# A change to a kernel

A Trainium2 kernel in Tile for eight cores. Each change is traced through the code before it is run; then its result is given, and at the end why.

## The inputs

From the reference program:

~~~python
kernel_name = 'mk_macaron_d1_jaxref_r8_7b8864'
_drawn_inputs = setup_float32
def setup_float32(seed: int=0):
    np.random.seed(seed)
    _w = jnp.asarray
    def _L0_attn_setup():
        import jax, jax.numpy as jnp
        import numpy as np
        B, S, E, H, G = (2, 256, 256, 16, 4)
        D = E // H
        key = jax.random.key(0)
        ks = jax.random.split(key, 7)
        scale = 1.0 / np.sqrt(E)
        x = jax.random.normal(ks[0], (B, S, E), dtype=jnp.float32)
        Wq = jax.random.normal(ks[1], (H, E, D), dtype=jnp.float32) * scale
        bq = jax.random.normal(ks[2], (H, D), dtype=jnp.float32) * 0.02
        Wk = jax.random.normal(ks[3], (G, E, D), dtype=jnp.float32) * scale
        bk = jax.random.normal(ks[4], (G, D), dtype=jnp.float32) * 0.02
        Wv = jax.random.normal(ks[5], (G, E, D), dtype=jnp.float32) * scale
        bv = jax.random.normal(ks[6], (G, D), dtype=jnp.float32) * 0.02
        return {'x': x, 'Wq': Wq, 'bq': bq, 'Wk': Wk, 'bk': bk, 'Wv': Wv, 'bv': bv}
    _L0_attn_in = _L0_attn_setup()
    def _L0_ffn_setup():
        import jax, jax.numpy as jnp
        import numpy as np
        H, I, E = (256, 512, 8)
        B, S = (2, 256)
        key = jax.random.key(0)
        ks = jax.random.split(key, 5)
        scale = 0.02
        return {'hidden_states': jax.random.normal(ks[0], (B, S, H), dtype=jnp.float32), 'router_w': jax.random.normal(ks[1], (H, E), dtype=jnp.float32) * scale, 'gate_w': jax.random.normal(ks[2], (E, H, I), dtype=jnp.float32) * scale, 'up_w': jax.random.normal(ks[3], (E, H, I), dtype=jnp.float32) * scale, 'down_w': jax.random.normal(ks[4], (E, I, H), dtype=jnp.float32) * scale}
    _L0_ffn_in = _L0_ffn_setup()
    _d = {'L0_attn_x': _L0_attn_in['x'], 'L0_attn_Wq': _L0_attn_in['Wq'], 'L0_attn_bq': _L0_attn_in['bq'], 'L0_attn_Wk': _L0_attn_in['Wk'], 'L0_attn_bk': _L0_attn_in['bk'], 'L0_attn_Wv': _L0_attn_in['Wv'], 'L0_attn_bv': _L0_attn_in['bv'], 'L0_ffn_router_w': _L0_ffn_in['router_w'], 'L0_ffn_gate_w': _L0_ffn_in['gate_w'], 'L0_ffn_up_w': _L0_ffn_in['up_w'], 'L0_ffn_down_w': _L0_ffn_in['down_w']}
    _x0 = _d['L0_attn_x']
    _d['L0_attn_x'] = jax.random.normal(jax.random.fold_in(jax.random.key(0), 1), (8, 256, 256), dtype=_x0.dtype)
    del _x0
    return _d
def setup_float32(seed=0):
    import zlib
    import numpy as np
    out = dict(_drawn_inputs(seed))
    spreads = {}
    factors = {'L0_attn_bq': 8.0,
     'L0_attn_bk': 8.0,
     'L0_ffn_router_w': 4.376,
     'L0_ffn_gate_w': 4.08,
     'L0_ffn_up_w': 4.045,
     'L0_ffn_down_w': 4.043}
    for name, (base, spread) in spreads.items():
        noise = np.random.default_rng([zlib.crc32(name.encode()), seed]).standard_normal(out[name].shape)
        drawn = base * np.exp(spread * noise) if base else spread * noise
        out[name] = jnp.asarray(drawn.astype(out[name].dtype))
    for name, factor in factors.items():
        out[name] = (out[name] * factor).astype(out[name].dtype)
    return out
def setup_inputs():
    return {k: jnp.asarray(v).astype(jnp.bfloat16) for k, v in setup_float32(0).items()}
~~~

## The kernel

This version passes the check below. Parts that the changes do not touch are left out, as marked.

~~~python
import concourse.bass as bass
from concourse import mybir
from concourse.libnrt import ArmIdentity, get_dma_mask_from_physical
from concourse.replica_groups import get_hbm_peer
F32 = mybir.dt.float32
F16 = mybir.dt.float16
BF = mybir.dt.bfloat16
U32 = mybir.dt.uint32
I32 = mybir.dt.int32
A = mybir.AluOpType
ACT = mybir.ActivationFunctionType
AX = mybir.AxisListType
# ... lines 13 to 18 stand in the diff
    half = ("hbm", None, None)
    return {
        "L0_attn_x": (("core_a", "core_b", "hbm"), None, None),
        "L0_ffn_gate_w": half,
        "L0_ffn_up_w": half,
        "L0_ffn_down_w": half,
    }
def kernel(tc, ins, outs):
# ... lines 27 to 29 left out
    with tc.sbuf_pool(name="w", bufs=1) as wp, tc.sbuf_pool(name="s", bufs=2) as sp, tc.psum_pool(
        name="ps", bufs=4
    ) as pp:
        def pa(dt=F32, n=512, name="pa"):
            return pp.tile([P, n], dt, name=name, tag="pa", bufs=4)
        def pl(k, name="pl"):
            return pp.tile([P, 512], F32, name=name, tag=f"pl{k}", bufs=1)
        x0 = wp.tile([P, 2, 256], BF, name="x0")
# ... lines 38 to 40 left out
        gate = [wp.tile([P, 4, 2, 512], BF, name=f"gate{k}") for k in range(2)]
        up = [wp.tile([P, 4, 2, 512], BF, name=f"up{k}") for k in range(2)]
        down = [wp.tile([P, 4, 4, 256], BF, name=f"down{k}") for k in range(2)]
        sync_dep = mybir.DependencyInfo(mybir.DependencyClass.Sync, mybir.DependencyReason.DATA)
        loads = []
        def load(out, in_):
            d = nc.sync.dma_start(out=out, in_=in_)
            if len(loads) >= DEPTH:
                tc.add_manual_dep(d.ins, loads[-DEPTH].ins.name, sync_dep, reason="pace")
            loads.append(d)
        for i in range(4):
            load(gate[0][:, i], ins["L0_ffn_gate_w"][i].rearrange("(p j) i -> p j i", j=2))
            load(up[0][:, i], ins["L0_ffn_up_w"][i].rearrange("(p j) i -> p j i", j=2))
            load(down[0][:, i], ins["L0_ffn_down_w"][i].rearrange("(c p) h -> p c h", p=P))
# ... lines 55 to 64 left out
        zer = wp.tile([P, 512], F16, name="zer")
        nc.vector.memset(zer[:], 0.0)
        mones = wp.tile([P, P], BF, name="mones")
        nc.vector.memset(mones[:], -1.0 / 256.0)
        ones16 = wp.tile([P, 256], F16, name="ones16")
# ... lines 70 to 75 stand in the diff
            t = wp.tile([P, P], dt, name=name)
            nc.gpsimd.affine_select(
                out=t[:], in_=onesf[:], pattern=[[-1, P]], compare_op=A.is_equal, fill=0.0, base=0, channel_multiplier=1
            )
            return t
        idb = diag(BF, "idb")
        tri = wp.tile([P, P], F16, name="tri")
        nc.gpsimd.affine_select(
            out=tri[:], in_=onesf[:], pattern=[[1, P]], compare_op=A.is_gt, fill=0.0, base=0, channel_multiplier=-1
        )
        iota8 = wp.tile([P, NE], F32, name="iota8")
        nc.gpsimd.iota(
            iota8[:], pattern=[[1, NE]], base=0, channel_multiplier=0, allow_small_or_imprecise_dtypes=True
        )
        off8 = wp.tile([P, NE], F16, name="off8")
        nc.gpsimd.iota(
            off8[:], pattern=[[2, NE]], base=0, channel_multiplier=0, allow_small_or_imprecise_dtypes=True
        )
        iota_l = wp.tile([P, 12, CAP], F16, name="iota_l")
        for lo, n in ((0, 8), (8, 4)):
# ... lines 96 to 104 left out
        iota = wp.tile([P, NE, CAP], F16, name="iota")
        nc.gpsimd.tensor_copy(out=iota[:], in_=iota_l[:, bass.ds(nc.gpsimd.snap((pid_pool % 2) * 4), NE)])
        id16 = diag(F16, "id16")
        idf = diag(F32, "idf")
# ... lines 109 to 129 left out
        vau = wp.tile([P, 2, 4, 17], F16, name="vau")
        nc.gpsimd.memset(vau[:], 1.0)
# ... lines 132 to 137 left out
        rwf = wp.tile([P, 2, NE], F32, name="rwf")
        rwh = wp.tile([P, 2, NE], BF, name="rwh")
        rwl = wp.tile([P, 2, NE], BF, name="rwl")
        def prepare_router():
            ncs_ps = pa(name="ncs_ps")
            for j in range(2):
                nc.tensor.matmul(ncs_ps[:, 0:NE], lhsT=mones[:], rhs=rwb[:, j], start=j == 0, stop=j == 1)
            nc.vector.tensor_tensor(
                out=rwf[:], in0=rwb[:], in1=ncs_ps[:, 0:NE].unsqueeze(1).to_broadcast([P, 2, NE]), op=A.add
            )
# ... lines 148 to 159 stand in the diff
                nc.vector.bn_aggr(out=self.mv[:, t], in_=self.st[:, t])
            def stats(self, x, t):
                self.bn(x, t)
                self.aggr(t)
# ... lines 164 to 169 stand in the diff
                    op0=A.subtract, op1=A.mult,
                )
        def warm(wm, n, cols=512):
# ... lines 173 to 188 stand in the diff
                ps = ps or pa(name="rt_ps")
                self.lg[lo] = ps[:, 0 : n * NE].rearrange("p (t e) -> p t e", t=n)
                self.cd[lo] = ps[:, 256 : 256 + n * NE].rearrange("p (t e) -> p t e", t=n)
            def transpose(self, t, ps, on_act):
                v = ps[:].bitcast(self.xdt)[:, 0:256].rearrange("p (j n) -> p j n", j=2)
                for j in range(2):
                    nc.tensor.transpose(v[:, j], self.x[:, t, bass.ds(j, P, step=2)], self.ident[:])
                if on_act:
                    nc.scalar.copy(out=self.xT[:, t], in_=v)
                else:
                    nc.vector.tensor_copy(out=self.xT[:, t], in_=v)
            def logits(self, lo, hi):
                terms = [(j, rw) for j in range(2) for rw in self.rws]
                for t in range(lo, hi):
                    for i, (j, rw) in enumerate(terms):
                        nc.tensor.matmul(
                            self.lg[lo][:, t - lo], lhsT=self.xT[:, t, j], rhs=rw[:, j], start=i == 0,
                            stop=i == len(terms) - 1,
                        )
            def pick(self, lo, hi):
                for t in range(lo, hi):
                    nc.vector.max(out=self.m8[:, t], in_=self.lg[lo][:, t - lo])
                for t in range(lo, hi):
                    nc.vector.max_index(out=self.ix[:, t], in_max=self.m8[:, t], in_values=self.lg[lo][:, t - lo])
                nc.vector.tensor_tensor(
                    out=self.oh[:, lo:hi], in0=iota8[:].unsqueeze(1).to_broadcast([P, hi - lo, NE]),
                    in1=self.ix[:, lo:hi, 0:1].to_broadcast([P, hi - lo, NE]), op=A.is_equal,
                )
            def rank(self, lo, hi):
# ... lines 218 to 224 stand in the diff
                nc.vector.tensor_tensor(out=self.cj[:, lo:hi], in0=self.cd[lo], in1=self.oh[:, lo:hi], op=A.mult)
# ... lines 226 to 241 stand in the diff
                    if j in act:
# ... lines 243 to 253 stand in the diff
                    nc.vector.tensor_copy(out=self.dT[:, t], in_=v)
            def prob(self):
                mlg = sp.tile([P, 2], F32, name="mlg")
                nc.vector.tensor_tensor(out=mlg[:], in0=self.m8[:, :, 0], in1=self.nrm.rstd[:], op=A.mult)
                th = sp.tile([P, 2], F32, name="th")
                nc.scalar.activation(out=th[:], in_=mlg[:], func=ACT.Tanh, scale=0.5)
                self.sc = sp.tile([P, 2], F32, name="sc")
                nc.vector.tensor_scalar(out=self.sc[:], in0=th[:], scalar1=1.0, scalar2=0.25, op0=A.add, op1=A.mult)
        def gate_up(i, src, col):
            gu_ps = pa(name="gu_ps")
            gu = gu_ps[:].rearrange("p (k m c) -> p k m c", k=2, m=4)
            for k, w in ((0, gate), (1, up)):
                for m in range(4):
                    for j in range(2):
                        nc.tensor.matmul(
                            gu[:, k, m], lhsT=w[i // 4][:, i % 4, j, m * P : (m + 1) * P],
                            rhs=src[:, j, col * CAP : (col + 1) * CAP], start=j == 0, stop=j == 1,
                        )
            sg = sp.tile([P, 4, CAP], F32, name="sg", bufs=3)
            nc.scalar.activation(out=sg[:], in_=gu[:, 0], func=ACT.Silu)
            h = sp.tile([P, 4, CAP], F16, name="h", bufs=8)
            nc.vector.tensor_tensor(out=h[:], in0=sg[:], in1=gu[:, 1], op=A.mult)
            return h
        def ffn_down(k, dst, on_act, pairs):
            y_ps = pl(k, name=f"y_ps{k}")
            for c in range(4):
                for r, i, h in pairs:
                    nc.tensor.matmul(
                        y_ps[CAP * r : CAP * (r + 1), 0:256], lhsT=h[:, c], rhs=down[i // 4][:, i % 4, c], start=c == 0,
                        stop=c == 3,
                    )
            if on_act:
# ... lines 286 to 291 stand in the diff
                for t in range(2):
                    nc.tensor.matmul(o_ps[t][:, 0:256], lhsT=rt.dT[:, t, k], rhs=y[:], start=k == 0, stop=k == 3)
            return o_ps
        def combine(rt, o_ps, xo, t):
            nc.vector.scalar_tensor_tensor(
                out=xo[:, t], in0=o_ps[t][:, 0:256], scalar=rt.sc[:, t : t + 1], in1=rt.x[:, t], op0=A.mult, op1=A.add
            )
        def first_ffn(x, xo):
            wm = pa(name="wm")
            warm(wm, 4)
            nrm = Norm()
            rt = Route(x, BF, idb, (rwh, rwl), nrm)
            rt.room(0, 2)
            for t in range(2):
                rt.transpose(t, pl(t, name="xT_ps"), True)
            nrm.stats(x, 0)
            prepare_router()
            nrm.stats(x, 1)
            nrm.scale(0, 2)
            nc.scalar.preload_act_table_set("silu_and_others")
            warm(wm, 2, 256)
            rt.logits(0, 2)
            warm(wm, 4, 256)
            rt.pick(0, 2)
            rt.rank(0, 2)
            warm(wm, 2)
            nrm.on_dve(x, 0)
            rt.codes(0, 2)
# ... lines 320 to 331 stand in the diff
            h1 = gate_up(1, xs[0], 1)
            h2 = gate_up(2, xs[0], 2)
            ffn_down(0, ys[0], True, [(0, 0, h0), (1, 1, h1)])
            g0 = gate_up(0, xr, 0)
            g1 = gate_up(1, xr, 1)
            g2 = gate_up(2, xr, 2)
            ffn_down(2, ys[2], False, [(0, 0, g0), (1, 1, g1)])
            to_peer((yr[0][:], ys[2][:], cc.sems[1]))
            rt.prob()
            g3 = gate_up(3, xr, 3)
            h3 = gate_up(3, xs[0], 3)
            rt.back(0, False)
            ffn_down(3, ys[3], True, [(0, 2, g2), (1, 3, g3)])
            to_peer((yr[1][:], ys[3][:], cc.sems[2]))
            nc.scalar.preload_act_table_set("natural_log_exp_and_others")
            ffn_down(1, ys[1], False, [(0, 2, h2), (1, 3, h3)])
            rt.back(1, False)
            for i in range(2):
                cc.wait_inc(cc.sems[1 + i], 16, acquire=[yr[i][:]])
            wm = pa(name="wm")
            warm(wm, 1)
            o_ps = unpermute(rt, [ys[0], ys[1], yr[0]], 0)
            warm(wm, 1)
            unpermute(rt, [yr[1]], 3, o_ps)
            return rt, o_ps
        class Wide:
# ... lines 358 to 364 stand in the diff
                    out=c[:], in0=self.rz[t][:], scalar1=1.0 / 60000.0, scalar2=512.0, op0=A.max, op1=A.min
                )
# ... lines 367 to 385 stand in the diff
            negm = wp.tile([P, P], F32, name="negm")
            nc.gpsimd.memset(negm[:], 0.0)
            nc.gpsimd.affine_select(
                out=negm[:], in_=negm[:], pattern=[[-1, P]], compare_op=A.is_ge, fill=-3e38, base=0, channel_multiplier=1
# ... lines 390 to 396 stand in the diff
                for t in range(2):
                    nrm.on_dve(x, t)
                for t in range(2):
                    tp = pa(F16, 1024, name="tp")
                    tv = tp[:, 0:256].rearrange("p (j n) -> p j n", j=2)
                    for j in range(2):
                        nc.tensor.transpose(tv[:, j], nrm.xn[:, t, bass.ds(j, P, step=2)], id16[:])
# ... lines 404 to 410 stand in the diff
                rt.logits(0, 2)
                rt.pick(0, 2)
                rt.prob()
                oh = sp.tile([P, 2, 12], F32, name="ohw")
                for t in range(2):
                    for lo, n in ((0, 8), (8, 4)):
                        nc.vector.tensor_scalar(
                            out=oh[:, t, lo : lo + n], in0=rt.oh[:, t, 0:n], scalar1=rt.sc[:, t : t + 1], scalar2=None,
                            op0=A.mult,
                        )
                w = sp.tile([P, 2, NE], F32, name="ww")
                for t in range(2):
                    nc.gpsimd.tensor_copy(out=w[:, t], in_=oh[:, t, bass.ds(nc.gpsimd.snap((pid_pool % 2) * 4), NE)])
                if acc is not x:
                    nc.vector.tensor_copy(out=acc[:], in_=x[:])
                for hf in range(2):
                    with tc.For_i(0, 4, 1) as i:
                        h = sp.tile([P, 4, 256], F16, name="wh")
                        for m in range(4):
                            gu = [pl(k, name="wgu") for k in range(2)]
# ... lines 431 to 436 left out
                            sg = sp.tile([P, 256], F32, name="wsg")
# ... lines 438 to 450 left out
            def attention():
                norm()
                with tc.For_i(0, 4, 1) as g:
# ... lines 454 to 458 left out
                    for n in range(2):
                        dst = kv[:, 256 + 16 * n : 272 + 16 * n]
                        nc.tensor.matmul(dst, lhsT=ones16[:, 0:P], rhs=bvr[:, bass.ds(g * 16, 16)], start=True, stop=False)
                        for j in range(2):
                            nc.tensor.matmul(
                                dst, lhsT=xnT[:, j, n * P : (n + 1) * P], rhs=wv[:, bass.ds(g, 1), j], start=False, stop=j == 1
# ... lines 465 to 469 left out
                    for t in range(4):
                        q_ps = pl(0, name="wq_ps")
                        for n in range(2):
                            dst = q_ps[0:16, n * P : (n + 1) * P]
                            nc.tensor.matmul(dst, lhsT=bq4[:, bass.ds(g, 1), 0:16], rhs=tsel[:, t], start=True, stop=False)
                            for j in range(2):
                                nc.tensor.matmul(
                                    dst, lhsT=wqc[:, bass.ds(g * 4 + t, 1), j], rhs=xnT[:, j, n * P : (n + 1) * P],
# ... lines 478 to 481 left out
                        for n in range(2):
# ... lines 483 to 510 left out
                            o_ps = pl(3, name="wo")
# ... lines 512 to 515 left out
                            cols = bass.ds(g * 64 + t * 16, 16)
# ... lines 517 to 524 left out
        def middle(rt1, o_ps, x, xo, rt2):
            nrm, nrm2 = Norm(), rt2.nrm
            wm = pa(name="wm")
# ... lines 528 to 545 left out
            def project(n):
                cols = slice(n * P, (n + 1) * P)
                ps = pa(name="kv_ps")
# ... lines 549 to 553 left out
                for t in range(4):
                    for j in range(2):
                        nc.tensor.matmul(
                            qv[n][:, t], lhsT=wq[:, j, t].rearrange("p g d -> p (g d)"), rhs=xnT[:, j, cols], start=False,
                            stop=t == 3 and j == 1,
                        )
                nc.tensor.matmul(kv[n][1], lhsT=ones16[:, 0:P], rhs=bvr[:], start=True, stop=False)
                for j in range(2):
                    nc.tensor.matmul(kv[n][1], lhsT=xnT[:, j, cols], rhs=wv[:, :, j], start=False, stop=j == 1)
# ... lines 563 to 568 left out
                k_block(0, n)
            def values(n):
                nc.vector.tensor_copy(out=vau[:, n, :, 0:16], in_=kv[n][1])
                for g in range(1, 4):
# ... lines 573 to 578 stand in the diff
                nc.tensor.matmul(
                    s[:], lhsT=kbd[:, g, kt * P : (kt + 1) * P], rhs=qT[:, qt].rearrange("p t n -> p (t n)"), start=True,
                    stop=True,
                )
            def soften(g, kt, qt):
                p = sp.tile([P, 4, P], F16, name="p", bufs=6)
                nc.scalar.activation(
                    out=p[:].rearrange("p t n -> p (t n)"), in_=sps[g, kt, qt][:], func=ACT.Exp, scale=0.25
                )
                return p
            def causal(p):
# ... lines 590 to 603 stand in the diff
            warm(wm, 4)
            combine(rt1, o_ps, x, 0)
            nrm.stats(x, 0)
            combine(rt1, o_ps, x, 1)
            nrm.scale(0, 1)
            nrm.on_dve(x, 0)
            nrm.stats(x, 1)
            turn(0)
            turned(0)
            nrm.scale(1, 2)
            warm(wm, 1)
            project(0)
            nrm.on_dve(x, 1)
            keys(0)
            nc.scalar.copy(out=qT[:, 0], in_=qv[0])
            warm(wm, 1, 256)
# ... lines 620 to 632 left out
            nc.scalar.copy(out=qT[:, 1], in_=qv[1])
# ... lines 634 to 641 left out
            pc = {0: soften(0, 1, 1)}
            causal(pc[0])
            score(0, 0, 1)
            attend0(1)
            pb = {0: soften(0, 0, 1)}
            score(1, 1, 1)
# ... lines 648 to 658 stand in the diff
                if g == 3:
                    rt2.pick(0, 1)
                if g < 3:
                    score(g + 1, 1, 1)
                attend1(g - 1)
                pb[g] = soften(g, 0, 1)
# ... lines 665 to 726 stand in the diff
        x3 = wp.tile([P, 2, 256], BF, name="x3")
        xr = wp.tile([P, 2, 256], F16, name="xr")
        yr = [wp.tile([P, 256], F16, name=f"yr{i}") for i in range(2)]
        ev = [wp.tile([P, 8, 256], BF, name=f"ev{t}") for t in range(2)]
        root = {(a.node_id_4, a.logical): a.pa for a in (ArmIdentity(k, n=512) for k in range(512)) if a.logical % 8 == 0}
        with tc.collective(
            replica_groups=[list(range(8))], shared_outs=[t[:] for t in (xr, *yr, *ev, gate[1], up[1], down[1])], sems=11
        ) as cc:
            def to_peer(*moves):
                for arm in tc.SwitchCoreId([E.Pool], n=128):
                    peer = get_hbm_peer(arm.pa)
                    for dst, src, sem in moves:
                        cc.remote_dma(
                            dst, src, remote_sem=sem, pid=peer.peer_pid, routing_id=peer.peer_routing_id,
                            dma_engine_mask=peer.peer_dma_mask,
                        )
            with tc.manual_schedule(engines={E.PE, E.Activation, E.DVE, E.Pool}):
                nc.scalar.preload_act_table_set("natural_log_exp_and_others")
                rt1, o_ps = first_ffn(x0, x1)
                pad_attention_weights()
                to_peer(
                    *[
                        (w[1][:, i], w[0][:, i], cc.sems[3 + i])
                        for i in range(4)
                        for w in (gate, up, down)
                    ]
# ... lines 753 to 766 stand in the diff
                rank = arm.logical % 8
                to = root[arm.node_id_4, arm.logical - rank]
                mask = get_dma_mask_from_physical(arm.pa.phys, to.phys)
                if rank:
# ... lines 771 to 775 left out
                else:
                    for t in range(2):
                        nc.sync.dma_start(out=out_d[0, t * P : (t + 1) * P, :], in_=x3[:, t])
                    for t in range(2):
                        rows = slice(t * P, (t + 1) * P)
                        for far, r in ((0, slice(1, 4)), (1, slice(4, 8))):
                            cc.wait_inc(cc.sems[7 + 2 * t + far], 32 if far else 48, acquire=[ev[t][:, r]])
                            nc.sync.dma_start(out=out_d[r, rows, :].rearrange("r p h -> p r h"), in_=ev[t][:, r])
~~~

## The check

Each version is built for the chip and then run in the instruction-level simulator with its race detector on. The run must end, and the outputs must be finite and agree with the reference within bounds. A version can fail by a data race, a semaphore race, a deadlock, NaN or inf, wrong values, a read of memory that it has not written, or a refusal by the build. The simulator fills memory that was never written with NaN and refuses most reads of bytes that still belong to an earlier tile. Tile gives a tile its slot at its first write; tiles of one tag take their slots in the order in which the code first writes them, while other ready work may be reordered; a deadlock over slots is found when the kernel is built.

## Change 1, to the kernel above

~~~diff
--- before.py
+++ after.py
@@ -13,6 +13,7 @@
 E = mybir.EngineType
 P = 128
 CAP = 64
+SCAP = 32
 DEPTH = 4
 NE = 8
 def input_shard_spec():
@@ -70,6 +71,10 @@
         nc.vector.memset(ones16[:], 1.0)
         big16 = wp.tile([P, P], F16, name="big16")
         nc.gpsimd.memset(big16[:], 64.0)
+        mhalf = wp.tile([P, 1], F32, name="mhalf")
+        nc.gpsimd.memset(mhalf[:], -0.5)
+        two16 = wp.tile([P, P], F16, name="two16")
+        nc.gpsimd.memset(two16[:], 2.0)
         epst = wp.tile([P, 1], F32, name="epst")
         nc.vector.memset(epst[:], 1e-5)
         def diag(dt, name):
@@ -148,12 +153,12 @@
             nc.vector.tensor_copy(out=rwh[:], in_=rwf[:])
             nc.vector.tensor_tensor(out=rwl[:], in0=rwf[:], in1=rwh[:], op=A.subtract)
         class Norm:
-            def __init__(self):
-                self.st = sp.tile([P, 2, 6], F32, name="st")
-                self.mv = sp.tile([P, 2, 2], F32, name="mv")
-                self.lnv = sp.tile([P, 2], F32, name="lnv")
-                self.rstd = sp.tile([P, 2], F32, name="rstd")
-                self.xn = sp.tile([P, 2, 256], F16, name="xn")
+            def __init__(self, tag=""):
+                self.st = sp.tile([P, 2, 6], F32, name=tag + "st")
+                self.mv = sp.tile([P, 2, 2], F32, name=tag + "mv")
+                self.lnv = sp.tile([P, 2], F32, name=tag + "lnv")
+                self.rstd = sp.tile([P, 2], F32, name=tag + "rstd")
+                self.xn = sp.tile([P, 2, 256], F16, name=tag + "xn")
             def bn(self, x, t):
                 nc.vector.bn_stats(out=self.st[:, t], in_=x[:, t])
             def aggr(self, t):
@@ -164,6 +169,17 @@
             def scale(self, lo, hi):
                 nc.scalar.activation(out=self.lnv[:, lo:hi], in_=self.mv[:, lo:hi, 1], func=ACT.Ln, bias=epst[:])
                 nc.scalar.activation(out=self.rstd[:, lo:hi], in_=self.lnv[:, lo:hi], func=ACT.Exp, scale=-0.5)
+            def scale_pool(self, t):
+                vpe = sp.tile([P, 1], F32, name="vpe")
+                nc.gpsimd.tensor_scalar(
+                    out=vpe[:], in0=self.mv[:, t, 1:2], scalar1=1e-5, scalar2=None, op0=A.add
+                )
+                nc.gpsimd.tensor_tensor(out=self.rstd[:, t : t + 1], in0=vpe[:], in1=mhalf[:], op=A.pow)
+            def on_pool(self, x, t):
+                nc.gpsimd.tensor_scalar(
+                    out=self.xn[:, t], in0=x[:, t], scalar1=self.mv[:, t, 0:1], scalar2=self.rstd[:, t : t + 1],
+                    op0=A.subtract, op1=A.mult,
+                )
             def on_dve(self, x, t):
                 nc.vector.tensor_scalar(
                     out=self.xn[:, t], in0=x[:, t], scalar1=self.mv[:, t, 0:1], scalar2=self.rstd[:, t : t + 1],
@@ -173,16 +189,17 @@
             for _ in range(n):
                 nc.tensor.matmul(wm[:, 0:cols], lhsT=zer[:, 0:P], rhs=zer[:, 0:cols], start=True, stop=True)
         class Route:
-            def __init__(self, x, xdt, ident, rws, nrm):
-                self.x, self.xdt, self.ident, self.rws, self.nrm = x, xdt, ident, rws, nrm
-                self.xT = sp.tile([P, 2, 2, P], xdt, name="xT")
-                self.m8 = sp.tile([P, 2, 8], F32, name="m8")
-                self.ix = sp.tile([P, 2, 8], U32, name="ix")
-                self.oh = sp.tile([P, 2, NE], F16, name="oh")
-                self.cj = sp.tile([P, 2, NE], F32, name="cj")
-                self.code = sp.tile([P, 2], F32, name="code")
-                self.disp = sp.tile([P, 2, NE * CAP], F16, name="disp")
-                self.dT = sp.tile([P, 2, 4, P], F16, name="dT")
+            def __init__(self, x, xdt, ident, rws, nrm, split=False, tag=""):
+                self.x, self.xdt, self.ident, self.rws, self.nrm, self.split = x, xdt, ident, rws, nrm, split
+                self.cap = SCAP if split else CAP
+                self.xT = sp.tile([P, 2, 2, P], xdt, name=tag + "xT")
+                self.m8 = sp.tile([P, 2, 8], F32, name=tag + "m8")
+                self.ix = sp.tile([P, 2, 8], U32, name=tag + "ix")
+                self.oh = sp.tile([P, 2, NE], F16, name=tag + "oh")
+                self.cj = sp.tile([P, 2, NE], F32, name=tag + "cj")
+                self.code = sp.tile([P, 2], F32, name=tag + "code")
+                self.disp = sp.tile([P, 2, NE, self.cap], F16, name=tag + f"disp{self.cap}")
+                self.dT = sp.tile([P, 2, NE * self.cap // P, P], F16, name=tag + f"dT{self.cap}")
                 self.lg, self.cd = {}, {}
             def room(self, lo, hi, ps=None):
                 n = hi - lo
@@ -218,7 +235,7 @@
                 for t in range(lo, hi):
                     cd = self.cd[lo][:, t - lo]
                     nc.tensor.matmul(cd, lhsT=ones16[:, 0:P], rhs=off8[:], start=True, stop=False)
-                    for u in range(t):
+                    for u in range(0 if self.split else t):
                         nc.tensor.matmul(cd, lhsT=ones16[:, 0:P], rhs=self.oh[:, u], start=False, stop=False)
                     nc.tensor.matmul(cd, lhsT=tri[:], rhs=self.oh[:, t], start=False, stop=True)
             def codes(self, lo, hi):
@@ -226,16 +243,16 @@
                 nc.vector.tensor_reduce(out=self.code[:, lo:hi], in_=self.cj[:, lo:hi], axis=AX.X, op=A.add)
             def dispatch(self, t, lo, hi):
                 nc.vector.tensor_scalar(
-                    out=self.disp[:, t, lo:hi], in0=iota[:].rearrange("p e c -> p (e c)")[:, lo:hi],
-                    scalar1=self.code[:, t : t + 1], scalar2=None, op0=A.is_equal,
+                    out=self.disp[:, t, lo:hi], in0=iota[:, lo:hi, 0 : self.cap], scalar1=self.code[:, t : t + 1],
+                    scalar2=None, op0=A.is_equal,
                 )
             def slots(self, hf, dst, act):
-                cols = slice(hf * 256, hf * 256 + 256)
+                ex = slice(hf * 4, hf * 4 + 4)
                 ps = [pl(2 * hf + j, name=f"xs_ps{j}") for j in range(2)]
                 for j in range(2):
                     for t in range(2):
                         nc.tensor.matmul(
-                            ps[j][:, 0:256], lhsT=self.nrm.xn[:, t, bass.ds(j, P, step=2)], rhs=self.disp[:, t, cols],
+                            ps[j][:, 0:256], lhsT=self.nrm.xn[:, t, bass.ds(j, P, step=2)], rhs=self.disp[:, t, ex],
                             start=t == 0, stop=t == 1,
                         )
                 for j in range(2):
@@ -243,11 +260,23 @@
                         nc.scalar.copy(out=dst[:, j], in_=ps[j][:, 0:256])
                     else:
                         nc.vector.tensor_copy(out=dst[:, j], in_=ps[j][:, 0:256])
-            def back(self, t, on_act):
-                ps = pa(F16, 1024, name="dT_ps")
-                v = ps[:, 0:512].rearrange("p (k n) -> p k n", k=4)
-                for k in range(4):
-                    nc.tensor.transpose(v[:, k], self.disp[:, t, k * P : (k + 1) * P], id16[:])
+            def slots_of(self, t, dst, ps, act):
+                for j in range(2):
+                    nc.tensor.matmul(
+                        ps[j], lhsT=self.nrm.xn[:, t, bass.ds(j, P, step=2)], rhs=self.disp[:, t], start=True, stop=True
+                    )
+                for j in range(2):
+                    if j in act:
+                        nc.scalar.copy(out=dst[:, j], in_=ps[j])
+                    else:
+                        nc.vector.tensor_copy(out=dst[:, j], in_=ps[j])
+            def back(self, t, on_act, ps=None):
+                ps = ps or pa(F16, 1024, name="dT_ps")
+                n = NE * self.cap // P
+                d = self.disp[:, t].rearrange("p e c -> p (e c)")
+                v = ps[:, 0 : n * P].rearrange("p (k n) -> p k n", k=n)
+                for k in range(n):
+                    nc.tensor.transpose(v[:, k], d[:, k * P : (k + 1) * P], id16[:])
                 if on_act:
                     nc.scalar.copy(out=self.dT[:, t], in_=v)
                 else:
@@ -286,6 +315,41 @@
                 nc.scalar.copy(out=dst[:], in_=y_ps[:, 0:256])
             else:
                 nc.vector.tensor_copy(out=dst[:], in_=y_ps[:, 0:256])
+        def gate_up2(i, src, ps=None):
+            ps = ps or pa(name="gu_ps")
+            gu = ps[:].rearrange("p (k e m c) -> p k e m c", k=2, e=2, m=4)
+            for e in range(2):
+                for k, w in ((0, gate), (1, up)):
+                    for m in range(4):
+                        for j in range(2):
+                            nc.tensor.matmul(
+                                gu[:, k, e, m], lhsT=w[(i + e) // 4][:, (i + e) % 4, j, m * P : (m + 1) * P],
+                                rhs=src[:, j, (i + e) * SCAP : (i + e + 1) * SCAP], start=j == 0, stop=j == 1,
+                            )
+            sg = sp.tile([P, 2, 4, SCAP], F32, name="sg2", bufs=3)
+            nc.scalar.activation(
+                out=sg[:].rearrange("p e m c -> p (e m c)"), in_=ps[:, 0:256], func=ACT.Silu
+            )
+            h = sp.tile([P, 2, 4, SCAP], F16, name="h2", bufs=8)
+            nc.vector.tensor_tensor(
+                out=h[:].rearrange("p e m c -> p (e m c)"), in0=sg[:].rearrange("p e m c -> p (e m c)"),
+                in1=ps[:, 256:512], op=A.mult,
+            )
+            return h
+        def down2(b, hs, ps, dst, on_act):
+            for c in range(4):
+                for r in range(4):
+                    nc.tensor.matmul(
+                        ps[SCAP * r : SCAP * (r + 1), 0:256], lhsT=hs[r // 2][:, r % 2, c], rhs=down[b][:, r, c],
+                        start=c == 0, stop=c == 3,
+                    )
+            if on_act:
+                nc.scalar.copy(out=dst[:], in_=ps[:, 0:256])
+            else:
+                nc.vector.tensor_copy(out=dst[:], in_=ps[:, 0:256])
+        def unpermute2(rt, t, ys, ps):
+            for k in range(2):
+                nc.tensor.matmul(ps[:, 0:256], lhsT=rt.dT[:, t, k], rhs=ys[k][:], start=k == 0, stop=k == 1)
         def unpermute(rt, slots, first, o_ps=None):
             o_ps = o_ps or [pa(name="o_ps") for t in range(2)]
             for k, y in enumerate(slots, first):
@@ -320,12 +384,12 @@
             nrm.on_dve(x, 1)
             xs = [sp.tile([P, 2, 256], F16, name=f"xs{hf}") for hf in range(2)]
             for t in range(2):
-                rt.dispatch(t, 256, 512)
+                rt.dispatch(t, 4, 8)
             rt.slots(1, xs[1], (0, 1))
             to_peer((xr[:], xs[1][:], cc.sems[0]))
             cc.wait_inc(cc.sems[0], 16, acquire=[xr[:]])
             for t in range(2):
-                rt.dispatch(t, 0, 256)
+                rt.dispatch(t, 0, 4)
             rt.slots(0, xs[0], (0,))
             ys = [sp.tile([P, 256], F16, name=f"ys{k}") for k in range(4)]
             h0 = gate_up(0, xs[0], 0)
@@ -358,7 +422,7 @@
             def __init__(self):
                 self.rz = [wp.tile([P, 16], F32, name=f"rz{t}") for t in range(2)]
                 self.bad = wp.tile([P, 2, 16], F16, name="bad")
-                self.most = wp.tile([1, 1], I32, name="most")
+                self.most = wp.tile([1, 2], I32, name="most")
             def sums(self, t):
                 c = sp.tile([P, 16], F32, name="rzc")
                 nc.gpsimd.tensor_scalar(
@@ -367,19 +431,37 @@
                 d = sp.tile([P, 16], F32, name="rzd")
                 nc.gpsimd.tensor_tensor(out=d[:], in0=c[:], in1=self.rz[t][:], op=A.subtract)
                 nc.gpsimd.tensor_scalar(out=self.bad[:, t], in0=d[:], scalar1=0.0, scalar2=0.0, op0=A.is_equal, op1=A.is_equal)
-            def count(self, ps, rts):
-                for k, rt in enumerate(rts):
-                    for t in range(2):
-                        nc.tensor.matmul(
-                            ps[:, k * NE : (k + 1) * NE], lhsT=ones16[:, 0:P], rhs=rt.oh[:, t], start=t == 0, stop=t == 1
-                        )
-                n = len(rts) * NE
+            def count(self, ps, rt1, rt2):
+                for t in range(2):
+                    nc.tensor.matmul(ps[:, 0:NE], lhsT=ones16[:, 0:P], rhs=rt1.oh[:, t], start=t == 0, stop=t == 1)
                 nc.tensor.matmul(
-                    ps[:, n : n + 32], lhsT=big16[:], rhs=self.bad[:].rearrange("p t h -> p (t h)"), start=True, stop=True
-                )
-                nc.vector.tensor_reduce(out=self.most[:], in_=ps[0:1, 0 : n + 32], axis=AX.X, op=A.max)
-            def load(self):
-                return nc.values_load(self.most[0:1, 0:1], min_val=0, max_val=16384)
+                    ps[:, NE : NE + 32], lhsT=big16[:], rhs=self.bad[:].rearrange("p t h -> p (t h)"), start=True, stop=True
+                )
+                nc.tensor.matmul(ps[:, NE + 32 : 3 * NE + 32], lhsT=two16[:], rhs=rt2.oh[:], start=True, stop=True)
+                nc.vector.tensor_reduce(out=self.most[:, 0:1], in_=ps[0:1, 0 : 3 * NE + 32], axis=AX.X, op=A.max)
+                nc.vector.tensor_reduce(out=self.most[:, 1:2], in_=ps[0:1, 0 : NE + 32], axis=AX.X, op=A.max)
+            def load(self, k):
+                return nc.values_load(self.most[0:1, k : k + 1], min_val=0, max_val=16384)
+        def more_slots(rt, xo):
+            with tc.For_i(0, P // SCAP - 1, 1):
+                nc.vector.tensor_scalar(out=rt.code[:], in0=rt.code[:], scalar1=float(SCAP), scalar2=None, op0=A.subtract)
+                for t in range(2):
+                    rt.dispatch(t, 0, NE)
+                    xs = sp.tile([P, 2, 256], F16, name="mxs")
+                    ps = pl(0, name="mxs_ps")
+                    rt.slots_of(t, xs, [ps[:, j * 256 : (j + 1) * 256] for j in range(2)], (0, 1))
+                    rt.back(t, True, pl(1, name="mdT_ps")[:].bitcast(F16))
+                    ys = []
+                    for b in range(2):
+                        hs = [gate_up2(4 * b + 2 * k, xs, pl(k, name="mgu")) for k in range(2)]
+                        y = sp.tile([P, 256], F16, name="mys")
+                        down2(b, hs, pl(2 + b, name="my_ps"), y, True)
+                        ys.append(y)
+                    o = pl(2, name="mo")
+                    unpermute2(rt, t, ys, o)
+                    nc.vector.scalar_tensor_tensor(
+                        out=xo[:, t], in0=o[:, 0:256], scalar=rt.sc[:, t : t + 1], in1=xo[:, t], op0=A.mult, op1=A.add
+                    )
         def wide_path(xs, xo):
             x = wp.tile([P, 2, 256], F32, name="wx")
             xnT = wp.tile([P, 2, 256], F16, name="wxnT")
@@ -390,7 +472,7 @@
             )
             nc.vector.tensor_copy(out=x[:], in_=xs[:])
             def norm():
-                nrm = Norm()
+                nrm = Norm("w")
                 for t in range(2):
                     nrm.stats(x, t)
                 nrm.scale(0, 2)
@@ -404,7 +486,7 @@
                     nc.vector.tensor_copy(out=xnT[:, :, t * P : (t + 1) * P], in_=tv)
                 return nrm
             def ffn(acc):
-                rt = Route(x, F32, idf, (rwf,), norm())
+                rt = Route(x, F32, idf, (rwf,), norm(), tag="w")
                 rt.room(0, 2)
                 for t in range(2):
                     rt.transpose(t, pl(t, name="xT_ps"), True)
@@ -573,6 +655,8 @@
                     k_block(g, n)
             pv = [pl(2 + i, name=f"pv{i}") for i in range(2)]
             pvv = [t[:, 0:272].rearrange("p (g t d) -> p g t d", g=4, t=4) for t in pv]
+            last = pv[0][:, 272:340]
+            lastv = last.rearrange("p (t d) -> p t d", t=4)
             sps = {}
             def score(g, kt, qt):
                 sps[g, kt, qt] = s = pa(name="s")
@@ -590,14 +674,16 @@
                 nc.vector.tensor_tensor(out=p[:], in0=p[:], in1=keep[:], op=A.mult)
             rz = wide.rz
             tmp = [sp.tile([P, 16, 16], F32, name=f"tmp{t}") for t in range(2)]
-            def finish(t):
-                ov = pv[t][:, 0:272].rearrange("p (h d) -> p h d", d=17)
-                nc.vector.reciprocal(out=rz[t][:], in_=ov[:, :, 16])
+            def finish(t, src, lo, hi):
+                ov = src.rearrange("p (h d) -> p h d", d=17)
+                c = slice(lo * 16, hi * 16)
+                nc.vector.reciprocal(out=rz[t][:, lo:hi], in_=ov[:, :, 16])
                 nc.vector.tensor_tensor(
-                    out=tmp[t][:], in0=ov[:, :, 0:16], in1=rz[t][:].unsqueeze(2).to_broadcast([P, 16, 16]), op=A.mult
+                    out=tmp[t][:, lo:hi], in0=ov[:, :, 0:16], in1=rz[t][:, lo:hi].unsqueeze(2).to_broadcast([P, hi - lo, 16]),
+                    op=A.mult,
                 )
                 nc.vector.tensor_tensor(
-                    out=xo[:, t], in0=tmp[t][:].rearrange("p h d -> p (h d)"), in1=x[:, t], op=A.add
+                    out=xo[:, t, c], in0=tmp[t][:, lo:hi].rearrange("p h d -> p (h d)"), in1=x[:, t, c], op=A.add
                 )
             biases(0)
             biases(1)
@@ -648,11 +734,13 @@
             attend0(2)
             score(1, 0, 1)
             attend0(3)
-            finish(0)
+            finish(0, pv[0][:, 0:272], 0, 16)
+            wide.sums(0)
             def attend1(g):
+                dst = lastv if g == 3 else pvv[1][:, g]
                 for t in range(4):
-                    nc.tensor.matmul(pvv[1][:, g, t], lhsT=pc[g][:, t], rhs=vau[:, 1, g], start=True, stop=False)
-                    nc.tensor.matmul(pvv[1][:, g, t], lhsT=pb[g][:, t], rhs=vau[:, 0, g], start=False, stop=True)
+                    nc.tensor.matmul(dst[:, t], lhsT=pc[g][:, t], rhs=vau[:, 1, g], start=True, stop=False)
+                    nc.tensor.matmul(dst[:, t], lhsT=pb[g][:, t], rhs=vau[:, 0, g], start=False, stop=True)
             for g in range(1, 4):
                 pc[g] = soften(g, 1, 1)
                 causal(pc[g])
@@ -665,62 +753,71 @@
                 if g < 3:
                     score(g + 1, 0, 1)
                 if g == 1:
+                    warm(pl(0, name="wm"), 1)
                     rt2.transpose(0, pl(0, name="xT_ps"), False)
                     nrm2.stats(xo, 0)
-                    wm = pl(2, name="wm")
+                    nrm2.scale_pool(0)
+                    nrm2.on_pool(xo, 0)
                 if g == 2:
                     rt2.room(0, 1, pl(1, name="rt_ps"))
                     rt2.logits(0, 1)
-                if g < 3:
+                    wm = pl(0, name="wm")
                     warm(wm, 1)
+            nc.scalar.preload_act_table_set("silu_and_others")
+            finish(1, pv[1][:, 0:204], 0, 12)
             attend1(3)
             rt2.rank(0, 1)
-            warm(wm, 3)
-            finish(1)
-            for t in range(2):
-                wide.sums(t)
+            warm(wm, 2)
+            finish(1, last, 12, 16)
+            wide.sums(1)
         def second_ffn(rt1, rt):
             nrm, x = rt.nrm, rt.x
+            xs = [sp.tile([P, 2, 256], F16, name=f"xs{t}") for t in range(2)]
+            ys = [[sp.tile([P, 256], F16, name=f"ys{t}{b}") for b in range(2)] for t in range(2)]
+            hs = [[], []]
+            o_ps = []
+            def gu(t, k):
+                hs[t].append(gate_up2(2 * k, xs[t]))
+            def dn(t, b, on_act):
+                down2(b, hs[t][2 * b : 2 * b + 2], pl(2 * t + b, name="y_ps"), ys[t][b], on_act)
+            def un(t):
+                o_ps.append(pa(name="o_ps"))
+                unpermute2(rt, t, ys[t], o_ps[t])
+            rt.transpose(1, pl(0, name="xT_ps"), True)
+            rt.codes(0, 1)
+            rt.dispatch(0, 0, NE)
+            nrm.stats(x, 1)
+            nrm.scale_pool(1)
+            nrm.on_pool(x, 1)
+            ps = pa(name="xs_ps")
+            rt.slots_of(0, xs[0], [ps[:, j * 256 : (j + 1) * 256] for j in range(2)], (0, 1))
             rt.room(1, 2)
-            rt.transpose(1, pl(0, name="xT_ps"), True)
-            nrm.stats(x, 1)
-            rt.codes(0, 1)
-            rt.dispatch(0, 0, 512)
-            wm = pa(name="wm")
-            warm(wm, 2, 256)
             rt.logits(1, 2)
-            nrm.scale(0, 2)
-            nc.scalar.preload_act_table_set("silu_and_others")
-            nrm.on_dve(x, 0)
+            rt.back(0, True)
+            gu(0, 0)
             rt.pick(1, 2)
-            rt.back(0, True)
-            warm(wm, 3, 256)
             rt.rank(1, 2)
-            warm(wm, 4, 256)
-            nrm.on_dve(x, 1)
             rt.codes(1, 2)
-            xs = [sp.tile([P, 2, 256], F16, name=f"xs{hf}") for hf in range(2)]
-            rt.dispatch(1, 0, 512)
-            rt.slots(0, xs[0], (0,))
-            rt.slots(1, xs[1], (0,))
-            rt.back(1, False)
-            hh = []
-            ys = [sp.tile([P, 256], F16, name=f"ys{k}") for k in range(4)]
-            def dn(k):
-                ffn_down(k, ys[k], k != 3, [(0, 2 * k, hh[2 * k]), (1, 2 * k + 1, hh[2 * k + 1])])
-            for i in range(NE):
-                hh.append(gate_up(i, xs[i // 4], i % 4))
-                if i == 2:
-                    rt.prob()
-                if i == 3:
-                    wide.count(pl(3, name="cnt_ps"), (rt1, rt))
-                if i == 5:
-                    dn(0)
-            most = wide.load()
-            dn(1)
-            dn(2)
-            dn(3)
-            return most, unpermute(rt, ys, 0)
+            rt.dispatch(1, 0, NE)
+            gu(0, 1)
+            rt.slots_of(1, xs[1], [pl(2 + j, name="xs_ps")[:, 0:256] for j in range(2)], (0,))
+            gu(0, 2)
+            rt.back(1, True)
+            gu(0, 3)
+            rt.prob()
+            wide.count(pl(3, name="cnt_ps"), rt1, rt)
+            dn(0, 0, True)
+            gu(1, 0)
+            dn(0, 1, True)
+            gu(1, 1)
+            gu(1, 2)
+            gu(1, 3)
+            dn(1, 0, True)
+            un(0)
+            most = wide.load(0)
+            dn(1, 1, False)
+            un(1)
+            return most, o_ps
         wide = Wide()
         x1 = wp.tile([P, 2, 256], F32, name="x1")
         x2 = wp.tile([P, 2, 256], F32, name="x2")
@@ -753,14 +850,16 @@
                 )
                 for i in range(4):
                     cc.wait_inc(cc.sems[3 + i], 48, acquire=[w[1][:, i] for w in (gate, up, down)])
-                rt2 = Route(x2, F32, idf, (rwf,), Norm())
+                rt2 = Route(x2, F32, idf, (rwf,), Norm(), split=True)
                 middle(rt1, o_ps, x1, x2, rt2)
                 most, o_ps = second_ffn(rt1, rt2)
                 with tc.If(most > CAP):
-                    wide_path(x0, x2)
-                    nc.vector.memset(rt2.sc[:], 0.0)
-                    for t in range(2):
-                        nc.vector.memset(o_ps[t][:, 0:256], 0.0)
+                    more_slots(rt2, x2)
+                    with tc.If(wide.load(1) > CAP):
+                        wide_path(x0, x2)
+                        nc.vector.memset(rt2.sc[:], 0.0)
+                        for t in range(2):
+                            nc.vector.memset(o_ps[t][:, 0:256], 0.0)
                 for t in range(2):
                     combine(rt2, o_ps, x3, t)
             for arm in tc.SwitchCoreId([E.Pool, E.SP], n=256):
~~~

### Trace

1. Hunks in diff order.
 - `SCAP = 32`; constants `mhalf` [P,1] F32 and `two16` [P,P] F16, both in `wp`.
 - `Norm` takes a tag prefix and gains `scale_pool` and `on_pool`.
 - `Route` gains `split`, `cap`, a 4-D `disp` and a `dT` sized by `cap`. `rank`, `dispatch`, `slots` and `back` follow, and `slots_of` is new.
 - New `gate_up2`, `down2`, `unpermute2` (tags sg2, h2).
 - `first_ffn` dispatches by expert index.
 - `most` becomes [1,2]; `count` and `load(k)` change; `more_slots` is new; the wide path gets "w" tags.
 - `middle`: group 3 of query tile 1 goes to `pv[0][:, 272:340]`, `finish` takes ranges, `wm` moves from pl2 to pl0.
 - `second_ffn` is rewritten; a nested `tc.If` is added.

2. Does `dispatch` still produce the same matrix for the first FFN? `cap` is 64, so `iota[:, 4:8, 0:64]` is columns 256..511 of the old flat view, and `disp[:, t, 4:8]` holds the same 256 elements. In `slots`, `ex` is 0:4 or 4:8, again 256 columns. `back` has n = 8*64/128 = 4. Identical.

3. Split codes. `off8` steps by 2 per expert, and `ones16` sums it over 128 partitions, giving 256e; `tri` adds the strict rank within one tile. With `range(0 if self.split else t)` no earlier tile is added. A token is dispatched if its rank is below 32. The fill of `iota_l` is left out, but it must match code 256e + c for the unchanged first FFN. The largest value, 256*7+63 = 1855, is exact in F16.

4. Slot layout. `disp` flattens to e*32+c, 256 columns. `back` transposes two blocks of 128: block k, row 32r+c is expert 4k+r. `down2(b,...)` writes partitions 32r..32r+31 from `hs[r // 2][:, r % 2, c]` with `down[b][:, r, c]`. For b=1, r=3: `hs[t][2:4][1]` was made by `gate_up2(6)`, e=1, expert 7, and `down[1][:, 3]` is expert 7. `unpermute2` multiplies `dT[:, t, k]` by `ys[k]`. Indices agree.

5. PSUM accumulation bits in `down2`: four groups are interleaved over c in one bank. Does one `start` clear another? Each group occupies its own quadrant (0, 32, 64, 96), and the Trainium skill's PSUM page says a first matmul clears the bank only over the quadrants it writes. All four contract over the full K=128, so no row tiles differ. In `gate_up2`, j=0 and j=1 are adjacent for each 32-column group, so a later clear cannot catch an open group. Written columns are 2*2*4*32 = 512, all of what Silu and the multiply read.

6. `slots_of` for t=0 puts two 256-column outputs in one bank; each is a single start/stop matmul, and the second clears only bits. The copies follow both matmuls. For t=1 the banks are pl2 and pl3, split between ScalarE and VectorE. The rhs is [P,8,32] against a [P,256] output; the wide path already pairs a 3-D `wv[:, bass.ds(g, 1), j]` with a 2-D `dst`, with matching free counts, so the element count (256 = 256) governs.

7. GpSimd additions. `scale_pool` reads `mv` and writes `vpe` and `rstd`, all SBUF. `mhalf` is set by a memset before. Variance + 1e-5 is positive, so the power -0.5 is finite and equals the former exp(-0.5 ln). `on_pool` uses two F32 pointer scalars, one dtype. Is `pow` on a GpSimd tensor_tensor legal? The Trainium skill does not say; nothing printed contradicts it, so a small build risk remains. Each partition stays within one Q7 core, and Tile supplies the dependencies.

8. Are all rstd parts ready for `prob`? Tile 0: `nrm2.scale_pool(0)` at g == 1, after `finish(0,...)` wrote `xo[:, 0]`. Tile 1: in `second_ffn` after `nrm.stats(x, 1)`. `prob` comes after `pick(1, 2)`. `lnv` of this Norm is neither written nor read. Closed.

9. `middle`: the heads split. `finish(1, pv[1][:, 0:204], 0, 12)` reads 12*17 = 204 columns, groups 0..2. The loop runs `attend1(g - 1)` for g = 1, 2, 3, so groups 0, 1, 2 are written before it. `attend1(3)` then writes `lastv`, 4*17 = 68 columns, 272..340 of the pl2 bank. `finish(1, last, 12, 16)` reads them and fills `rz[1][:, 12:16]` and columns 192:256 of `xo`. `wide.sums(1)` follows and sees all 16; `wide.sums(0)` follows `finish(0)`.

10. Does anything still claim pl2 while pv[0] lives? The old `wm = pl(2, ...)` is gone. The next pl2 tile is `xs_ps` in `slots_of(1)`, after the last read. pl0 runs wm, xT_ps, wm, then xT_ps of `second_ffn`; each is last touched before the next is first written. pl1 holds rt_ps until `codes(0, 1)`, and is next taken by `dn(0, 1)`. pl3: pv1, xs_ps, cnt_ps, `dn(1, 1)`, in order.

11. Slot deadlock on `pa` with 4 buffers: xs_ps, rt_ps, dT_ps, gu(0,0) fill four. gu(0,1) needs one whose accessors are traced earlier; xs_ps is already copied. gu(0,2) and later reuse rt_ps after `codes(1, 2)`, and so on. Only two `o_ps` stay live. Every reuse points backward in program order, so no cycle. `h2` has 8 slots for 8 tiles; `sg2` rotates three. The Norm tags see a third user, whose predecessor `rt1.nrm` ended in `first_ffn`.

12. ACT tables: `silu_and_others` is preloaded after the last `soften`. Ln and Exp of the second norm are now on GpSimd, so ScalarE only copies, Silu and Tanh until the rare branch.

13. `count`: row 0 columns 0:8, 8:40 and 40:56 are written before the reductions over 0:56 and 0:40. `two16` doubles per-tile counts, so above 64 means above 32. `most[:, 1:2]` keeps the first-FFN and attention conditions for `wide_path`. The greatest value, 64*128 = 8192, is within 16384.

14. `more_slots`, trips 1 to 3: codes drop by 32, 64, 96. After trip 1, rank 5 of expert e becomes 256(e-1)+229, outside 0..31; rank 40 becomes 256e+8, selected. Ranks 96..127 match in trip 3. Contributions accumulate into `x2`, to which `combine` adds the first slots' part. PSUM order inside: pl0 xs, pl1 dT, then mgu on 0 and 1, y on 2 and 3, o on pl2 after y was copied. `ps[:, ...]` on the F16 bitcast has 1024 columns. No tile is reused early. If `wide_path` runs, `sc` and `o_ps` are zeroed as before.

15. Does `wide_path`'s second `sc` tile need `rt2.sc`'s slot? The tag has two slots. `rt1.sc` ended at `combine` in `middle`, and successive wide tiles can take that free slot. Route and Norm there now use their own tags. SBUF growth is some 32 KiB by tag against 208 KiB usable, with the printed weights at 48 KiB; the total cannot be formed, and the visible tiles leave wide room.

16. Semaphores: no `wait_inc` or `to_peer` changes, and `cc.sems[0..10]` keep their users. Removed blocks carried no waits.

17. Weighing: no race, missing writer, index error or slot cycle follows from the printed lines. The riskiest new access is `attend1(3)` into the bank that `finish(0)` read; it closes on trace order plus the absence of another pl2 tile until `slots_of(1)`. Residual risks are `pow` on GpSimd and the nested runtime branch with `wide.load(1)`. The forecast is a pass.

Verdict before the run: it passes the check (chance of passing: 80 in 100).

### Result

The version passed the check.

## Why change 1 passed

A near version deadlocked:

~~~text
concourse.bass_interp.DeadlockException: Deadlock detected!
Tile xn_3617 (needed by I-3604, BassTileConditionalBlock from kernel.py::858) is waiting for a slot of tag 'xn' (without tag= or offset=, a tile's tag is its name) of pool 's' (bufs=2); only 1 of that tag's slots is held (by xn_2482), but this control-flow block can't start until as many are free as its body uses.
If the tiles on a line above must be live at the same time, raise bufs= for their tag or give some of them another tag.
Core 0 deadlocked waiting for tile slot xn_3617 (space=SB, bytes=131072, tag=Some("xn_s_98")) in instruction I-3604
~~~

From that version to this one (the hunks that bear on the fault; 2 others are left out):

~~~diff
--- before.py
+++ after.py
@@ -154,10 +154,10 @@
             nc.vector.tensor_tensor(out=rwl[:], in0=rwf[:], in1=rwh[:], op=A.subtract)
         class Norm:
-            def __init__(self):
-                self.st = sp.tile([P, 2, 6], F32, name="st")
-                self.mv = sp.tile([P, 2, 2], F32, name="mv")
-                self.lnv = sp.tile([P, 2], F32, name="lnv")
-                self.rstd = sp.tile([P, 2], F32, name="rstd")
-                self.xn = sp.tile([P, 2, 256], F16, name="xn")
+            def __init__(self, tag=""):
+                self.st = sp.tile([P, 2, 6], F32, name=tag + "st")
+                self.mv = sp.tile([P, 2, 2], F32, name=tag + "mv")
+                self.lnv = sp.tile([P, 2], F32, name=tag + "lnv")
+                self.rstd = sp.tile([P, 2], F32, name=tag + "rstd")
+                self.xn = sp.tile([P, 2, 256], F16, name=tag + "xn")
             def bn(self, x, t):
                 nc.vector.bn_stats(out=self.st[:, t], in_=x[:, t])
@@ -473,5 +473,5 @@
             nc.vector.tensor_copy(out=x[:], in_=xs[:])
             def norm():
-                nrm = Norm()
+                nrm = Norm("w")
                 for t in range(2):
                     nrm.stats(x, t)
~~~

The fragile place is the `xn` tile of `rt2.nrm`. `more_slots` now calls `rt.slots_of`, which uses `self.nrm.xn` as `lhsT` inside `with tc.If(most > CAP)`. Before the change, no printed line in that branch read this tile. Now it is an operand there, so its slot can still be held when the nested block is reached.

The nested `with tc.If(wide.load(1) > CAP)` runs `wide_path`, where `ffn` and `attention` each call `norm()` and each `norm()` writes an `xn`. The rule comes from the message, about tag `xn`: this control-flow block can't start until as many of that tag's slots are free as its body uses.

In the near version, `nrm = Norm()` put those tiles on tag `xn`, `bufs=2`. One slot was held by `xn_2482`, and I-3604 waited for `xn_3617`. Likely `xn_2482` is the tile of `rt2.nrm`, and its release comes only after the enclosing branch, so the wait cannot end; the message does not say this.

Here `nrm = Norm("w")` with `name=tag + "xn"` moves the wide tiles to tag `wxn`. A held `xn` slot then no longer counts against the nested block. The near version was stopped by Tile, so it never reached a chip.

The trace in hindsight. The forecast was right. Step 11's "`h2` has 8 slots for 8 tiles" counts `second_ffn` alone, since `more_slots` makes eight more tiles on that tag. Step 12's "Ln and Exp of the second norm are now on GpSimd" is loose, since `scale_pool` replaces them by an add and a `pow`. The deciding remark is in step 15, "Route and Norm there now use their own tags", but it gives no reason. Step 14 followed PSUM reuse in `more_slots` and passed over the fact that `slots_of` keeps the second norm's `xn` live into the branch. Step 11 tested backward reuse of `pa` and never asked what a block needs free at its start. Step 17 ranked a PSUM bank as the riskiest place.

The pass settles the build doubts over `pow` and the nested branch. Step 3 rested on the left-out fill of `iota_l`. Step 15's "successive wide tiles can take that free slot" was a guess about the builder; the wide calls are left out.

To carry over. When new code inside an `If` starts to read a tile made outside it, count that tile's slot as held for any nested block that does not itself use the tile, and check that the tag still has as many slots free as the nested body uses.
